# A change to a kernel

A Trainium2 kernel in raw Bass for eight cores. Each change is traced through the code before it is run; then its result is given, and at the end why.

## The inputs

The reference program's inputs, by name, type and shape, before any split over the cores:

~~~text
L0_attn_hidden_states: float32 [4, 4096, 1024]
L0_attn_Wqkv_kernel: float32 [1024, 3072]
L0_attn_Wqkv_bias: float32 [3072]
L0_attn_Wo_kernel: float32 [1024, 1024]
L0_attn_Wo_bias: float32 [1024]
L0_attn_rope_cache: float32 [256, 32, 2]
L0_ffn_W_r: float32 [1024, 1024]
L0_ffn_W_k: float32 [1024, 1024]
L0_ffn_W_v: float32 [1024, 1024]
L0_ffn_mu_r: float32 [1024]
L0_ffn_mu_k: float32 [1024]
~~~

## The kernel

This version passes the check below. Parts that the changes do not touch are left out, as marked.

~~~python
import numpy as np
import ml_dtypes
import concourse.bass as bass
import concourse.mybir as mybir
from concourse.bass_utils import run_bass_kernel_spmd
from contextlib import ExitStack
F32 = mybir.dt.float32
F16 = mybir.dt.float16
BF16 = mybir.dt.bfloat16
AF = mybir.ActivationFunctionType
ALU = mybir.AluOpType
AX = mybir.AxisListType
AP = bass.AP
NH, HD, DM = 16, 64, 1024
NT = 18
FIRST, LAST = 2, 17
GROUPS = {1: [[0, 1], [2, 3, 4, 5], [6, 7, 8, 9], [10, 11, 12, 13], [14, 15, 16, 17]],
          3: [[2, 3], [4, 5], [6, 7], [8, 9, 10, 11], [12, 13, 14, 15], [16, 17]]}
BLOCKS = {1: ["k0", "r0", "k1", "v0", "r1", "v1", "k2", "r2", "v2", "k3", "r3", "v3", "k4", "r4", "v4"],
          3: ["k0", "r0", "v0", "k1", "r1", "v1", "k2", "r2", "v2", "k3", "r3", "v3", "k4", "r4", "v4", "k5", "r5", "v5"]}
PAIRS = {st: [(g, tl[2 * i:2 * i + 2], 256 * i) for g, tl in enumerate(GROUPS[st]) for i in range(len(tl) // 2)]
         for st in GROUPS}
PAIRS_TO = {st: [sum(1 for p in PAIRS[st] if p[0] <= g) for g in range(len(GROUPS[st]))] for st in GROUPS}
def in_steps(st, g):
    return st == 3 and g == 0
# ... lines 26 to 28 left out
        n, kn = 0, {"k": 0, "r": 0, "v": 0}
# ... lines 30 to 41 left out
UN, UK = units_of_ffn()
ORDER_KIND = {st: [None] * sum(1 for key in UN if key[0] == st) for st in GROUPS}
for _key, _n in UN.items():
    ORDER_KIND[_key[0]][_n] = _key
LN_LIST = [(1, t) for t in range(NT)] + [(2, t) for t in range(8)] + [(2, "H")] + [(2, t) for t in range(8, NT)]
LN_LIST += [(3, t) for t in range(FIRST, LAST + 1)]
LN = {key: n for n, key in enumerate(LN_LIST)}
BY_ACT = [(3, t) for t in range(4, 8)]
PE_TRANSPOSED = 6
def tp_of(key):
    n = LN[key]
    if n < PE_TRANSPOSED:
        return "tev", n + 1
    if key == (2, "H"):
        return "hw", 16
    before = sum(1 for m in range(PE_TRANSPOSED, n + 1) if m % 2 == n % 2 and LN_LIST[m] != (2, "H"))
    return f"tp{n % 2}", 16 * before
def slot(ph, t):
    return t % 8 if ph == 1 else (t + 2) % 8
APART = (6, 7, 8, 9)
STAY = 14
def slot_counts(plan):
    count, at = [0] * 8, {}
    for ph, t in plan:
        count[slot(ph, t)] += 16
        at[ph, t] = count[slot(ph, t)]
    return at
BY_POOL = [(2, t) for t in range(NT)] + [(3, t) for t in range(FIRST, APART[0])]
LD = slot_counts([(1, t) for t in range(NT)] + [(3, t) for t in range(APART[-1] + 1, STAY)])
LD.update(slot_counts(BY_POOL))
LD.update({(3, t): 16 for t in APART})
STO = slot_counts([(1, t) for t in range(NT)] + [(3, t) for t in range(FIRST, LAST + 1) if t not in APART])
STO.update(slot_counts([(2, t) for t in range(FIRST, STAY)]))
STO.update({(3, t): 16 for t in APART})
def ld_sem(ph, t):
    if ph == 3 and t in APART:
        return f"ldz{t}"
    return f"{'ldg' if (ph, t) in BY_POOL else 'ld'}{slot(ph, t)}"
def sto_sem(ph, t):
    if ph == 3 and t in APART:
        return f"stz{t}"
    return f"{'stg' if ph == 2 else 'sto'}{slot(ph, t)}"
STEPS = 22
FILL = {}
for _j in range(8):
    FILL[(18, 2 + _j) if _j < 6 else (19, _j - 6)] = ("fk", _j)
for _j in range(4):
    FILL[19, 2 + _j] = ("fr", (_j // 2, _j % 2))
for _j, _at in enumerate([(20, 3), (20, 5), (21, 2), (21, 3)]):
    FILL[_at] = ("fv", (_j // 2, _j % 2))
APPLY_AT = {(18, 5): 4, (19, 3): 5, (20, 1): 6, (20, 7): 7}
def units_at(t, n):
    own = []
    if t < NT:
        own += [("k", 0), ("k", 1)]
        if t >= 1:
            own += [("q", 0), ("q", 1)]
        own += [("v", 0), ("v", 1)]
    ahead = 4 if t == 4 else 0
    if n < 0:
        return own[:ahead]
    u = own[ahead + n:ahead + n + 1]
    if (t, n) in FILL:
        u = u + [FILL[t, n]]
    if n >= 6 and t == 4:
        u = u + [("b", n - 6)]
    if n >= 6 and 1 <= t - 4 <= LAST:
        u = u + [("o", n - 6)]
    return u
U2, EA, EO = {}, {}, {}
# ... lines 112 to 122 left out
STEP_OF = {(key[1][1], key[2]): key for key in U2_LIST if key[1][0] == "f"}
def made(st, kind, g, s):
    if in_steps(st, g):
        return "mu", U2[STEP_OF[kind, s]] + 1
    first = sum(1 for key in UK if key[:3] == (st, kind, 0)) if st == 3 else 0
    return f"m{kind}_{st}", UK[st, kind, g, s] - first + 1
def left(st, kind, g, s):
    if in_steps(st, g):
        return ("eo", EO[STEP_OF[kind, s]]) if kind == "v" else ("ea", EA[STEP_OF[kind, s]])
    return f"e{kind}_{st}", made(st, kind, g, s)[1]
def kv_slot(t):
    return 5 if t == 1 else t % 5
def window(i):
    return [0, 1, 2] if i == 1 else [i - 1, i, i + 1 if i < LAST else 1]
def build_nc():
# ... lines 138 to 143 left out
    wo_d = dt("wo", [DM, DM], F32, kind="ExternalInput").ap()
# ... lines 145 to 158 left out
    sb = lambda n, s, d: st.enter_context(nc.sbuf_tensor(n, s, d))
# ... lines 160 to 163 left out
    def shared(name, others):
        with ExitStack() as s0:
            tiles = [s0.enter_context(nc.sbuf_tensor(*o)) for o in others]
        return [sb(name, [128, 8, DM], F16)] + tiles
    wo_sb, th1 = shared("wo_sb", [("th1", [128, 4, DM], F32)])
    with ExitStack() as s0:
        s0.enter_context(nc.sbuf_tensor("th3_low", [128, 2, DM], F32))
        lnf30 = s0.enter_context(nc.sbuf_tensor("lnf30", [128, 8, 272], F16))
    wq_sb, th3 = shared("wq_sb", [("th3", [128, 4, DM], F32)])
    wka_sb, xk30, xr30 = shared("wka_sb", [("xk30", [128, 8, 512], F16), ("xr30", [128, 8, 512], F16)])
    wva_sb, xk31, xr31 = shared("wva_sb", [("xk31", [128, 8, 512], F16), ("xr31", [128, 8, 512], F16)])
    FFN_W = dict(k=wk_sb, r=wr_sb, v=wv_sb)
    ATT_W = dict(q=wq_sb, k=wka_sb, v=wva_sb, o=wo_sb)
# ... lines 177 to 181 left out
    negmu = sb("negmu", [128, 16], F32)
# ... lines 183 to 190 left out
    kq = sb("kq", [128, NT + 1, 2], F32)
    cb = sb("cb", [128, NT], F32)
# ... lines 193 to 197 left out
    FFN_TILES = [("lnf", [128, 2, 8, 272], F16), ("d_fm", [128, 8, 256], F16), ("t_sb", [128, 2, 512], F32),
# ... lines 199 to 201 left out
    ATT_TILES = [("ln2fm", [128, 2, 8, 128], F16), ("bqk", [128, 2 * DM], F16), ("k_tm", [128, DM], F16),
# ... lines 203 to 212 left out
    with ExitStack() as s3:
        for n, s, d in FFN3_TILES:
            ffn3[n] = s3.enter_context(nc.sbuf_tensor(n, s, d))
    with ExitStack() as s1:
        for n, s, d in FFN_TILES:
            ffn[n] = s1.enter_context(nc.sbuf_tensor(n, s, d))
    with ExitStack() as s2:
        for n, s, d in ATT_TILES:
            att[n] = s2.enter_context(nc.sbuf_tensor(n, s, d))
    pj = st.enter_context(nc.psum_tensor("pj", [128, 2, 512], F32))
    pv = st.enter_context(nc.psum_tensor("pv", [128, 2, 512], F32))
    sc = st.enter_context(nc.psum_tensor("sc", [128, 2, 1024], F32))
    def bank(st_, n):
        b = (n + (4 if st_ == 3 else 0)) % 8
        if b < 2:
            return pj[:, b, :]
        if b < 4:
            return pv[:, b - 2, :]
        return sc[:, (b - 4) // 2, 512 * (b % 2):512 * (b % 2) + 512]
# ... lines 232 to 234 left out
    names += [f"{n}{t}" for n in ("ldz", "stz") for t in APART]
    for stg in (1, 3):
        names += [f"{n}_{stg}" for n in ("pc", "mxk", "mxr", "mk", "mr", "mv", "ek", "er", "sq", "ev", "rd")]
    names += ["mu", "ea", "eo", "kb", "qb", "rk", "rq", "sqk", "sqq", "one", "kn", "qn", "nw", "nr", "kq", "cb", "zero",
              "tk", "tq", "ta", "score", "exp", "gate", "pvd", "nm"]
    S = {n: st.enter_context(nc.semaphore(n)) for n in names}
    xtile = lambda ph, t: ffn3[f"x3{t}"][:, :] if ph == 3 and t in APART else xs_sb[:, slot(ph, t), :]
    xkb = {1: [ffn["xk0"], ffn["xk1"]], 3: [xk30, xk31]}
    xrb = {1: [ffn["xr0"], ffn["xr1"]], 3: [xr30, xr31]}
    thb = {1: th1, 3: th3}
    d_fm, t_sb = ffn["d_fm"], ffn["t_sb"]
    tsb = {1: t_sb, 3: ffn3["t3"]}
    def kf_of(stg, g):
        if stg == 1:
            return [ffn["kf0"], ffn["kf1"]][g % 2][:, :, :]
        if len(GROUPS[3][g]) == 2:
            return xkb[3][g % 2][:, :, 256:512]
        return (ffn3["kf3a"] if g == 3 else ffn3["kf3b"])[:, :, :]
    def lnf_of(stg, p, off, dims):
        if stg == 3 and p == 0:
            return AP(lnf30, off, [[8 * 272, 128]] + dims)
        return AP(ffn["lnf"] if stg == 1 else ffn3["lnf3"], (p % 2) * 8 * 272 + off, [[2 * 8 * 272, 128]] + dims)
    def d_of(stg, p):
        if stg == 1:
            return d_fm[:, :, :]
        if p == 0:
            return xr30[:, :, 256:512]
        return (ffn3["d3a"] if p % 2 == 1 else ffn3["d3b"])[:, :, :]
    bo_in = att["attn_tm"][0:1, 0, :]
    def gpsimd_program(g):
        own = [0]
        def step(inst):
            own[0] += 1
            return inst.then_inc(S["pl"], 1)
        def weights(dst, src, cols, sem, lo=0, n=DM):
            g.dma_start(dst[:, :, lo:lo + n],
                        AP(src.tensor, cols + lo, [[src.shape[1], 128], [128 * src.shape[1], 8], [1, n]])
                        ).then_inc(S[sem], 16)
        def rstd(n):
            s = n % 4
            g.wait_ge(S["stt"], n + 1)
            step(g.tensor_scalar(mv[:, s, 2:3], mv[:, s, 1:2], 1e-5, None, ALU.add))
            g.wait_ge(S["pl"], own[0])
            if LN_LIST[n] in BY_ACT:
                step(g.tensor_tensor(mv[:, s, 3:4], mv[:, s, 2:3], consts[:, 0:1], ALU.pow))
                g.wait_ge(S["pl"], own[0])
                g.tensor_scalar(mv[:, s, 2:3], mv[:, s, 0:1], mv[:, s, 3:4], -1.0, ALU.mult, ALU.mult
                                ).then_inc(S["rs"], 1)
            else:
                g.tensor_tensor(mv[:, s, 3:4], mv[:, s, 2:3], consts[:, 0:1], ALU.pow).then_inc(S["rs"], 1)
        def chunk(dst, src, cols, c, sem):
            g.dma_start(dst[:, c, :], AP(src.tensor, c * 128 * src.shape[1] + cols, [[src.shape[1], 128], [1, DM]])
                        ).then_inc(S[sem], 16)
        def load(ph, t):
            src = xscr[t * 128:(t + 1) * 128, :]
            if ph == 3:
                g.wait_ge(S[sto_sem(2, t)], STO[2, t])
            g.dma_start(xtile(ph, t), src).then_inc(S[ld_sem(ph, t)], 16)
        g.wait_ge(S["ld0"], 16)
        g.wait_ge(S["ld1"], 16)
# ... lines 295 to 317 left out
                else:
                    chunk(wq_sb, wqkv_d, 0, c - 16, "wq")
            done = upto
        for t in range(4):
            g.wait_ge(S[sto_sem(1, t + 10)], STO[1, t + 10])
            g.wait_ge(S[sto_sem(1, t)], STO[1, t])
            load(2, t)
# ... lines 325 to 333 left out
        def stabiliser(i):
            a, b, c = window(i)
            g.wait_ge(S["kq"], i + 2)
            step(g.tensor_scalar(cbt[:, 0:1], kq[:, a, 0:1], kq[:, b, 0:1], kq[:, c, 0:1], ALU.max, ALU.max))
            g.wait_ge(S["pl"], own[0])
            step(g.tensor_tensor(cbt[:, 1:2], cbt[:, 0:1], kq[:, i + 1, 1:2], ALU.mult))
            g.wait_ge(S["pl"], own[0])
            step(g.tensor_tensor(cbt[:, 0:1], cbt[:, 1:2], consts[:, 1:2], ALU.pow))
            g.wait_ge(S["pl"], own[0])
            g.tensor_scalar(cb[:, i:i + 1], cbt[:, 0:1], -0.125, None, ALU.mult).then_inc(S["cb"], 1)
        for t in range(STEPS):
            if t == 6:
                rstd(LN[2, "H"])
            if t + 2 < NT:
# ... lines 348 to 356 left out
            if FIRST <= t - 5 < STAY:
                j = t - 5
                g.wait_ge(S["eo"], EO[t - 1, "o", 1])
                g.dma_start(xscr[j * 128:(j + 1) * 128, :], xtile(2, j)).then_inc(S[sto_sem(2, j)], 16)
            if 1 <= t <= 4:
                for c in (2 * t - 2, 2 * t - 1):
                    chunk(wo_sb, wo_d, 0, c, "wo")
            if t == 4:
                g.wait_ge(S["ap"], LN[2, 0] + 1)
                load(2, 8)
            if t == 18:
                g.wait_ge(S["rq"], NT - 1)
                g.wait_ge(S["qn"], NT - 1)
                load(3, 6)
                rstd(LN[3, 4])
            if t == 19:
                rstd(LN[3, 5])
                g.wait_ge(S["score"], 8 * 15)
                load(3, 7)
                load(3, 8)
                g.wait_ge(S["pvd"], 8 * 15)
                load(3, 9)
                rstd(LN[3, 6])
            if t == 20:
                rstd(LN[3, 7])
            if t == 6:
                g.wait_ge(S["ap"], LN[2, "H"] + 1)
                load(2, 9)
            if 10 <= t + 3 < NT:
# ... lines 386 to 389 left out
                load(3, t - 13)
            if 1 <= t - 2 <= LAST:
                stabiliser(t - 2)
        for u in range(8, LAST + 1):
            rstd(LN[3, u])
        for sn in ("wk0", "wk1", "wr0", "wr1", "wv"):
            g.wait_ge(S[sn], 16)
        for sn in ("wq", "wka", "wva", "wo"):
            g.wait_ge(S[sn], 128)
    def sync_program(y):
        def load(ph, t):
            src = x0_d if ph == 1 else xscr
            y.dma_start(xtile(ph, t), src[t * 128:(t + 1) * 128, :]).then_inc(S[ld_sem(ph, t)], 16)
        def ffn_transpose(stg, t):
            p = next(i for i, pr in enumerate(PAIRS[stg]) if t in pr[1])
            o = 16 + 128 * PAIRS[stg][p][1].index(t)
            y.wait_ge(S["ap"], LN[stg, t] + 1)
            if p >= 2:
                y.wait_ge(S[f"mxr_{stg}"], p - 1)
                y.wait_ge(S[f"pc_{stg}"], p)
            y.dma_start(lnf_of(stg, p, o, [[272, 8], [1, 128]]), ln_tm[:, LN[stg, t] % 2, :], transpose=True
                        ).then_inc(S[tp_of((stg, t))[0]], 16)
        def ffn_store(stg, t):
            g = next(i for i, tl in enumerate(GROUPS[stg]) if t in tl)
            y.wait_ge(S[f"rd_{stg}"], UK[stg, "v", g, (GROUPS[stg][g].index(t), 1)] + 1)
            dst = xscr[t * 128:(t + 1) * 128, :] if stg == 1 else out_d[(t - FIRST) * 128:(t - FIRST + 1) * 128, :]
            y.dma_start(dst, xtile(stg, t)).then_inc(S[sto_sem(stg, t)], 16)
        def load_after_store(ph, t):
            y.wait_ge(S[sto_sem(ph, t - 8)], STO[ph, t - 8])
            if ph == 3:
                y.wait_ge(S[sto_sem(2, t)], STO[2, t])
            load(ph, t)
# ... lines 422 to 444 left out
        def ln2_transpose(t):
            y.wait_ge(S["ap"], LN[2, t] + 1)
            y.wait_ge(S["mu"], U2[t - 2, "v", 1] + 1)
            y.dma_start(att["ln2fm"][:, t % 2, :, :], ln_tm[:, LN[2, t] % 2, :], transpose=True
                        ).then_inc(S[tp_of((2, t))[0]], 16)
# ... lines 450 to 505 left out
    def transposed(a, t):
        p = t // 2
        a.wait_ge(S["tpe"], t + 1)
        if p == 2:
            a.wait_ge(S["mxr_1"], 1)
            a.wait_ge(S["pc_1"], 2)
        a.activation(lnf_of(1, p, 16 + 128 * (t % 2), [[272, 8], [1, 128]]),
                     sc[:, t % 2, :].rearrange("p (c n) -> p c n", c=8), AF.Copy).then_inc(S["tev"], 1)
    def ffn_act(a, stg):
        for b in BLOCKS[stg]:
# ... lines 516 to 525 left out
            if kind == "k":
                kf = kf_of(stg, g)
                for j in range(8):
                    a.wait_ge(S[f"mk_{stg}"], made(stg, "k", g, j)[1])
                    if j == 0 and g >= 2:
                        sem, val = made(stg, "v", g - 2, (len(GROUPS[stg][g - 2]) - 1, 1))
                        a.wait_ge(S[sem], val)
                    a.activation(kf[:, j, 0:n], bank(stg, UN[stg, "k", g, j])[:, 0:n], AF.Relu
                                 ).then_inc(S[f"ek_{stg}"], 1)
                    if j >= 2 and j % 2 == 0:
                        a.wait_ge(S[f"ek_{stg}"], left(stg, "k", g, j - 1)[1])
                        a.activation(kf[:, j - 2:j, 0:n], kf[:, j - 2:j, 0:n], AF.Square
                                     ).then_inc(S[f"sq_{stg}"], 1)
                a.wait_ge(S[f"ek_{stg}"], left(stg, "k", g, 7)[1])
                a.activation(kf[:, 6:8, 0:n], kf[:, 6:8, 0:n], AF.Square).then_inc(S[f"sq_{stg}"], 1)
            elif kind == "r":
                for i in range(len(GROUPS[stg][g])):
                    for js in range(2):
                        a.wait_ge(S[f"mr_{stg}"], made(stg, "r", g, (i, js))[1])
                        if g >= 1 and i == 0 and js == 0:
                            sem, val = left(stg, "v", g - 1, (len(GROUPS[stg][g - 1]) - 1, 1))
                            a.wait_ge(S[sem], val)
                        a.activation(thb[stg][:, i, 512 * js:512 * (js + 1)], bank(stg, UN[stg, "r", g, (i, js)]),
                                     AF.Tanh, scale=0.5).then_inc(S[f"er_{stg}"], 1)
    def apply_by_act(a, t):
        n = LN[3, t]
        a.wait_ge(S["rs"], n + 1)
        a.wait_ge(S["ap"], n)
        sem, val = tp_of(LN_LIST[n - 2])
        a.wait_ge(S[sem], val)
        a.activation(ln_tm[:, n % 2, :], xtile(3, t), AF.Identity, bias=mv[:, n % 4, 2:3], scale=mv[:, n % 4, 3:4]
                     ).then_inc(S["ap"], 1)
    def scalar_program(a):
        def load(t):
            a.dma_start(xtile(1, t), x0_d[t * 128:(t + 1) * 128, :]).then_inc(S[ld_sem(1, t)], 16)
# ... lines 561 to 571 left out
        for t in range(STEPS):
            i = t - 3
            for n in range(-1, 8):
                if n >= 0 and 1 <= i <= LAST:
                    p = 8 * (i - 1) + n
                    a.wait_ge(S["score"], p + 1)
                    if n == 0:
                        a.wait_ge(S["cb"], i)
                    if p >= 3:
                        a.wait_ge(S["pvd"], p - 2)
                    a.activation(att["probs"][:, p % 3, :].rearrange("p (e k) -> p e k", e=2),
                                 AP(sc, (p % 2) * 1024, [[2048, 128], [512, 2], [1, 384]]), AF.Exp,
                                 bias=cb[:, i:i + 1], scale=0.125).then_inc(S["exp"], 1)
                for name, js in units_at(t, n):
                    if name in ("b", "o", "fv"):
# ... lines 587 to 631 left out
    own = [0]
    def step(inst):
        own[0] += 1
        return inst.then_inc(S["dve"], 1)
    def stats(v, key):
        n = LN[key]
        ph, t = key
        if t == "H":
            v.wait_ge(S["eo"], EO[5, "o", 1])
            x = xtile(2, 1)
        elif ph == 3 and t >= STAY:
            v.wait_ge(S["eo"], EO[t + 4, "o", 1])
            x = xtile(ph, t)
        else:
            v.wait_ge(S[ld_sem(ph, t)], LD[ph, t])
            x = xtile(ph, t)
        for h in range(2):
            step(v.bn_stats(bns[:, n % 2, 6 * h:6 * h + 6], x[:, 512 * h:512 * (h + 1)]))
        v.wait_ge(S["dve"], own[0])
        v.bn_aggr(mv[:, n % 4, 0:2], bns[:, n % 2, :]).then_inc(S["stt"], 1)
    def apply(v, key):
        n = LN[key]
        x = xtile(2, 1) if key[1] == "H" else xtile(*key)
        v.wait_ge(S["rs"], n + 1)
        if n >= 2:
            sem, val = tp_of(LN_LIST[n - 2])
            v.wait_ge(S[sem], val)
        if n >= 1 and LN_LIST[n - 1] in BY_ACT:
            v.wait_ge(S["ap"], n)
        v.tensor_scalar(ln_tm[:, n % 2, :], x, mv[:, n % 4, 0:1], mv[:, n % 4, 3:4], ALU.subtract, ALU.mult
                        ).then_inc(S["ap"], 1)
    def mix_delta(v, stg, p):
        g, tl, o = PAIRS[stg][p]
        col = lnf_of(stg, p, 15, [[272, 8], [1, 1]])
        end = lnf_of(stg, p - 1, 271, [[272, 8], [1, 1]])
        if stg == 3 and p == 1:
            v.wait_ge(S["tk"], 16 * NT)
            v.wait_ge(S["tq"], 16 * (NT - 1))
        for t in tl:
            sem, val = tp_of((stg, t))
            v.wait_ge(S[sem], val)
        if stg == 1 and p == 0:
            v.memset(col, 0.0).then_inc(S["pc_1"], 1)
        elif stg == 3 and p == 0:
            v.wait_ge(S["hc"], 1)
            v.tensor_copy(col, AP(hcol, 0, [[8, 128], [1, 8], [1, 1]])).then_inc(S["pc_3"], 1)
        elif tl[0] == FIRST:
            v.wait_ge(S["cst"], 64)
            v.tensor_scalar(col, end, bsel_sb[:, 0:1], None, ALU.mult).then_inc(S[f"pc_{stg}"], 1)
        else:
            v.tensor_copy(col, end).then_inc(S[f"pc_{stg}"], 1)
        v.wait_ge(S[f"pc_{stg}"], p + 1)
        step(v.tensor_tensor(d_of(stg, p), lnf_of(stg, p, 16, [[272, 8], [1, 256]]),
                             lnf_of(stg, p, 15, [[272, 8], [1, 256]]), ALU.subtract))
    def mix_part(v, stg, p, which, lo, hi):
        g, tl, o = PAIRS[stg][p]
        dst = (xkb if which == "k" else xrb)[stg][g % 2]
        moff = 8 if which == "k" else 0
        if lo == 0:
            v.wait_ge(S["dve"], own[0])
            if g >= 2:
                sem, val = made(stg, which, g - 2, 7 if which == "k" else (len(GROUPS[stg][g - 2]) - 1, 1))
                v.wait_ge(S[sem], val)
            if stg == 3 and which == "k" and g >= 2 and o == 256 and len(GROUPS[stg][g - 2]) == 2:
                sem, val = made(stg, "v", g - 2, (1, 1))
                v.wait_ge(S[sem], val)
        d = d_of(stg, p)
        for c in range(lo, hi):
            inst = v.scalar_tensor_tensor(dst[:, c, o:o + 256], d[:, c, :], negmu[:, moff + c:moff + c + 1],
                                          lnf_of(stg, p, 272 * c + 16, [[1, 256]]), ALU.mult, ALU.add)
        if hi == 8:
            inst.then_inc(S[f"mx{which}_{stg}"], 1)
    def mix(v, stg, p):
        mix_delta(v, stg, p)
        mix_part(v, stg, p, "k", 0, 8)
        mix_part(v, stg, p, "r", 0, 8)
    def norm_pair(v, stg, a, b):
        stats(v, (stg, a))
        stats(v, (stg, b))
        apply(v, (stg, a))
        apply(v, (stg, b))
    def gated(v, stg, g, i, js):
        u = UK[stg, "v", g, (i, js)]
        for sem, val in (left(stg, "r", g, (i, js)), made(stg, "v", g, (i, js))):
            v.wait_ge(S[sem], val)
        if u >= 2:
            v.wait_ge(S[f"rd_{stg}"], u - 1)
        src = pj[:, U2[STEP_OF["v", (i, js)]] % 2, :] if in_steps(stg, g) else bank(stg, UN[stg, "v", g, (i, js)])
        v.scalar_tensor_tensor(tsb[stg][:, u % 2, :], thb[stg][:, i, 512 * js:512 * (js + 1)], 1.0, src,
                               ALU.add, ALU.mult).then_inc(S[left(stg, "v", g, (i, js))[0]], 1)
    def residual(v, stg, g, i, js):
        u = UK[stg, "v", g, (i, js)]
        x = xtile(stg, GROUPS[stg][g][i])[:, 512 * js:512 * (js + 1)]
        sem, val = left(stg, "v", g, (i, js))
        v.wait_ge(S[sem], val)
        v.scalar_tensor_tensor(x, tsb[stg][:, u % 2, :], 0.25, x, ALU.mult, ALU.add).then_inc(S[f"rd_{stg}"], 1)
    def v_block(v, stg, g):
        before = None
        for i in range(len(GROUPS[stg][g])):
            for js in range(2):
                gated(v, stg, g, i, js)
                if before is not None:
                    residual(v, stg, g, *before)
                before = (i, js)
        residual(v, stg, g, *before)
    def ffn_groups(v):
        G = GROUPS[1]
        for g in range(len(G)):
            v_block(v, 1, g)
            if g + 2 < len(G):
                tl = G[g + 2]
                for i in range(0, len(tl), 2):
                    norm_pair(v, 1, tl[i], tl[i + 1])
                for i in range(len(tl) // 2):
                    mix(v, 1, PAIRS_TO[1][g + 1] + i)
            if g == 3:
                norm_pair(v, 2, 0, 1)
    def vector_program(v):
        v.memset(consts[:, 0:1], -0.5)
        v.memset(knq[:, :, :], 0.0)
        v.memset(row0[:, :], 0.0).then_inc(S["one"], 1)
        v.wait_ge(S["one"], 1)
        v.memset(row0[0:1, :], 1.0)
        v.memset(consts[:, 1:2], 0.5).then_inc(S["pre"], 1)
# ... lines 756 to 771 left out
        def gate(i, n):
            p = 8 * (i - 1) + n
            gi = 1 if i == FIRST else (2 if i == LAST else 0)
            edge = AP(att["probs"], (p % 3) * 768, [[3 * 768, 128], [256, 2], [384, 2], [1, 128]])
            msk = AP(gates_sb, gi * 256, [[768, 128], [128, 2], [0, 2], [1, 128]])
            v.wait_ge(S["exp"], p + 1)
            v.tensor_tensor(edge, edge, msk, ALU.mult).then_inc(S["gate"], 1)
        def norm(i, r):
            q = 4 * (i - 1) + r
            src = lambda off, w: AP(pv, (q % 2) * 512 + off, [[1024, 128], [65, 4], [1, w]])
            v.wait_ge(S["pvd"], 8 * (i - 1) + 2 * r + 2)
            step(v.tensor_scalar(zs[:, 0, :], src(64, 1), 1e-30, None, ALU.max))
            v.wait_ge(S["dve"], own[0])
            step(v.reciprocal(zs[:, 1, :], zs[:, 0, :]))
            v.wait_ge(S["dve"], own[0])
            if r == 0 and i >= 3:
                v.wait_ge(S["ta"], 16 * (i - 2))
            v.tensor_tensor(AP(att["attn_tm"], (i % 2) * DM + 256 * r, [[2 * DM, 128], [64, 4], [1, 64]]), src(0, 64),
                            AP(zs, 4, [[8, 128], [1, 4], [0, 64]]), ALU.mult).then_inc(S["nm"], 1)
# ... lines 791 to 793 left out
        def rope_products(t, src):
            par = 2 if t == 1 else t % 2
            step(v.tensor_tensor(heads(att["t1"], 0), heads(src, 0),
                                 AP(rt, par * 64, [[384, 128], [0, 8], [0, 2], [1, 64]]), ALU.mult))
            step(v.tensor_tensor(halves(att["t2"]), swapped(src),
                                 AP(rt, 192 + par * 64, [[384, 128], [0, 16], [32, 2], [1, 32]]), ALU.mult))
        def k_bias(t):
            v.wait_ge(S["ea"], EA[t, "k", 1])
            if t == 0:
                v.wait_ge(S["gb"], 16)
            v.tensor_tensor(att["k_tm"][:, :], att["k_tm"][:, :], att["bqk"][:, DM:2 * DM], ALU.add
                            ).then_inc(S["kb"], 1)
        def k_rope_a(t):
            v.wait_ge(S["kb"], t + 1)
            rope_products(t, att["k_tm"])
        def k_rope_b(t):
            v.wait_ge(S["dve"], own[0])
            if t >= 1:
                v.wait_ge(S["tk"], 16 * t)
            v.tensor_tensor(att["krot"][:, :], att["t1"][:, :], att["t2"][:, :], ALU.add).then_inc(S["rk"], 1)
        def q_bias(t):
            v.wait_ge(S["ea"], EA[t, "q", 1])
            v.tensor_tensor(att["q_tm"][:, :], att["q_tm"][:, :], att["bqk"][:, 0:DM], ALU.add
                            ).then_inc(S["qb"], 1)
        def q_rope_a(t):
            v.wait_ge(S["qb"], t)
            rope_products(t, att["q_tm"])
        def q_rope_b(t):
            v.wait_ge(S["dve"], own[0])
            if t >= 2:
                v.wait_ge(S["tq"], 16 * (t - 1))
            v.tensor_tensor(att["qrot"][:, :], att["t1"][:, :], att["t2"][:, :], ALU.add).then_inc(S["rq"], 1)
        def max_norm(src, dst, sem, ready, val):
            v.wait_ge(S[ready], val)
            step(v.tensor_reduce(nrm[:, :], src[:, :].rearrange("p (h d) -> p h d", h=NH), AX.X, ALU.add))
            v.wait_ge(S["dve"], own[0])
            v.tensor_reduce(dst, nrm[:, :], AX.X, ALU.max).then_inc(S[sem], 1)
        def spread_norms(t):
            v.wait_ge(S["nr"], 16 * (t + 1))
            v.tensor_reduce(kq[:, t, :], nall[:, :, :].rearrange("p k b -> p b k"), AX.X, ALU.max
                            ).then_inc(S["kq"], 1)
        def out_half(t, js):
            h = slice(512 * js, 512 * (js + 1))
            if t == 4:
                v.wait_ge(S["gc"], 32)
                v.wait_ge(S["mu"], U2[t, "b", js] + 1)
                v.tensor_tensor(att["bo16"][0:1, h], pj[0:1, U2[t, "b", js] % 2, :], bo_in[:, h], ALU.add
                                ).then_inc(S["eo"], 1)
            elif 1 <= t - 4 <= LAST:
                x = xtile(2, t - 4)[:, h]
                v.wait_ge(S["mu"], U2[t, "o", js] + 1)
                v.tensor_tensor(x, pj[:, U2[t, "o", js] % 2, :], x, ALU.add).then_inc(S["eo"], 1)
        def attended(i):
            return 1 <= i <= LAST
        for t in range(STEPS):
# ... lines 849 to 857 left out
            if t in (16, 17):
                stats(v, (3, t - 14))
            if t == 18:
                mix_part(v, 3, 0, "k", 0, 4)
            if t == 19:
                stats(v, (3, 5))
            if attended(i):
                gate(i, 1)
            if t + 2 < NT and t != 6:
                apply(v, (2, t + 2))
            if t in (16, 17):
                apply(v, (3, t - 14))
            if t == 18:
                mix_part(v, 3, 0, "k", 4, 8)
            if attended(i):
                gate(i, 2)
            if attended(i - 1):
                norm(i - 1, 3)
            if t < NT:
                k_bias(t)
                k_rope_a(t)
            if t == 18:
                stats(v, (3, 4))
            if attended(i):
                gate(i, 3)
            if t < NT:
                k_rope_b(t)
            if t == 6:
                apply(v, (2, t + 2))
            if t == 18:
                mix_part(v, 3, 0, "r", 0, 4)
            if t == 20:
                stats(v, (3, 7))
            if t == 21:
                residual(v, 3, 0, 0, 1)
                gated(v, 3, 0, 1, 0)
                gated(v, 3, 0, 1, 1)
            if attended(i):
                gate(i, 4)
                norm(i, 0)
            if t < NT:
                max_norm(att["sqn"], knq[:, t, 0:1], "kn", "sqk", t + 1)
            if 1 <= t < NT:
                q_bias(t)
            if t == 18:
                mix_part(v, 3, 0, "r", 4, 8)
            if t == 19:
                stats(v, (3, 6))
            if t == 20:
                gated(v, 3, 0, 0, 0)
            if attended(i):
                gate(i, 5)
            if 4 <= t <= NT + 1:
                spread_norms(t - 1)
            if 1 <= t < NT:
                q_rope_a(t)
# ... lines 914 to 916 left out
            if 1 <= t < NT:
                q_rope_b(t)
            if t == 20:
                gated(v, 3, 0, 0, 1)
                residual(v, 3, 0, 0, 0)
            out_half(t, 0)
            if attended(i):
                gate(i, 7)
            if 1 <= t < NT:
# ... lines 926 to 928 left out
                spread_norms(t - 1)
            if t == 17:
                mix_delta(v, 3, 0)
            if t == 19:
                mix_delta(v, 3, 1)
                mix_part(v, 3, 1, "k", 0, 8)
            if t == 5:
                stats(v, (2, "H"))
            if t == 9:
                v.wait_ge(S["hr"], 16)
                v.tensor_scalar(AP(hcol, 0, [[8, 128], [1, 8], [1, 1]]),
                                AP(hraw, 0, [[8, 128], [1, 8], [1, 1]]),
                                bsel_sb[:, 0:1], None, ALU.mult).then_inc(S["hc"], 1)
        residual(v, 3, 0, 1, 0)
        residual(v, 3, 0, 1, 1)
        mix_part(v, 3, 1, "r", 0, 8)
        mix(v, 3, 2)
        stats(v, (3, 8))
        stats(v, (3, 9))
# ... lines 948 to 968 left out
    def transpose(t, i):
        t.wait_ge(S["ap"], i + 1)
        if i == 0:
            t.wait_ge(S["idn"], 16)
        if i >= 2:
            t.wait_ge(S["tev"], i - 1)
        for c in range(8):
            last = t.matmul(sc[:, i % 2, 128 * c:128 * (c + 1)], ln_tm[:, i % 2, 128 * c:128 * (c + 1)], ident[:, :],
                            start=True, stop=True)
        last.then_inc(S["tpe"], 1)
    def ffn_pe(t, stg, lo=0, hi=None):
        for b in BLOCKS[stg]:
            kind, g = b[0], int(b[1:])
            if in_steps(stg, g):
                continue
            tl = GROUPS[stg][g]
            n = 128 * len(tl)
            subs = range(8) if kind == "k" else [(i, js) for i in range(len(tl)) for js in range(2)]
            if stg == 1 and b == "k0":
                for i in range(4):
                    transpose(t, i)
            if stg == 1 and b == "r0":
                t.wait_ge(S["ek_1"], 8)
                for i in range(4, PE_TRANSPOSED):
                    transpose(t, i)
            for s in subs:
                u = UN[stg, kind, g, s]
                if u < lo or hi is not None and u >= hi:
                    continue
                first = s in (0, (0, 0))
                if kind == "k" and first:
                    t.wait_ge(S[f"mxk_{stg}"], PAIRS_TO[stg][g])
                if kind == "r" and first:
                    t.wait_ge(S[f"mxr_{stg}"], PAIRS_TO[stg][g])
                if kind == "v" and first:
                    t.wait_ge(S[f"sq_{stg}"], 4 * (g + 1))
                if g == 0 and stg == 1 and kind == "k" and s in (0, 4):
                    t.wait_ge(S["wk0" if s == 0 else "wk1"], 16)
                if g == 0 and stg == 1 and kind == "r" and s in ((0, 0), (0, 1)):
                    t.wait_ge(S["wr0" if s == (0, 0) else "wr1"], 16)
                if g == 0 and stg == 1 and kind == "v" and first:
                    t.wait_ge(S["wv"], 16)
                if stg == 1 and 4 <= u < 8:
                    t.wait_ge(S["tev"], 4)
                if stg == 1 and 12 <= u < 16:
                    t.wait_ge(S["tev"], PE_TRANSPOSED)
                if u >= 8:
                    sem, val = left(*ORDER_KIND[stg][u - 8])
                    t.wait_ge(S[sem], val)
                elif stg == 3 and u < 4:
                    t.wait_ge(S["exp"], 8 * LAST)
                elif stg == 3 and u < 6:
                    t.wait_ge(S["eo"], EO[21, "o", u - 4])
                elif stg == 3:
                    t.wait_ge(S["nm"], 4 * LAST)
                ps = bank(stg, u)
                for c in range(8):
                    if kind == "k":
                        last = t.matmul(ps[:, 0:n], wk_sb[:, c, 128 * s:128 * (s + 1)], xkb[stg][g % 2][:, c, 0:n],
                                        start=(c == 0), stop=(c == 7))
                    else:
                        i, js = s
                        src = xrb[stg][g % 2] if kind == "r" else kf_of(stg, g)
                        last = t.matmul(ps, src[:, c, 128 * i:128 * (i + 1)],
                                        FFN_W[kind][:, c, 512 * js:512 * (js + 1)],
                                        start=(c == 0), stop=(c == 7))
                last.then_inc(S[f"m{kind}_{stg}"], 1)
    def tensor_program(t):
        ffn_pe(t, 1)
        def scores(i, n):
            p = 8 * (i - 1) + n
            if n == 0:
                t.wait_ge(S["tk"], 16 * min(i + 2, NT))
                t.wait_ge(S["tq"], 16 * i)
            if p >= 2:
                t.wait_ge(S["exp"], p - 1)
            for ci, w in enumerate(window(i)):
                for e in range(2):
                    h = slice(64 * e, 64 * e + 64)
                    last = t.matmul(sc[:, p % 2, 512 * e + 128 * ci:512 * e + 128 * (ci + 1)],
                                    att["kT"][h, kv_slot(w), n, :], att["qT"][h, i % 4, n, :], start=True, stop=True)
            last.then_inc(S["score"], 1)
        def values(i, n):
            p = 8 * (i - 1) + n
            q = p // 2
            t.wait_ge(S["gate"], p + 1)
            if n == 0:
                t.wait_ge(S["ea"], EA[min(i + 1, LAST), "v", 1])
            if n % 2 == 0 and q >= 2:
                t.wait_ge(S["nm"], q - 1)
            for e in range(2):
                h = 2 * n + e
                for ci, w in enumerate(window(i)):
                    last = t.matmul(pv[:, q % 2, 65 * (h % 4):65 * (h % 4) + 65],
                                    att["probs"][:, p % 3, 384 * e + 128 * ci:384 * e + 128 * (ci + 1)],
                                    att["vaug"][:, kv_slot(w), 65 * h:65 * h + 65],
                                    start=(ci == 0), stop=(ci == 2))
            last.then_inc(S["pvd"], 1)
        def unit(s, name, js):
            key = (s, name, js)
            u = U2[key]
            if s == 0 and js == 0:
                t.wait_ge(S["wka" if name == "k" else "wva"], 128)
            if s == 1 and name == "q" and js == 0:
                t.wait_ge(S["wq"], 128)
            if name == "k" and js == 0:
                sem, val = tp_of((2, s))
                t.wait_ge(S[sem], val)
            if name == "b" and js == 0:
                t.wait_ge(S["wo"], 128)
                t.wait_ge(S["gc"], 32)
            if name == "o" and js == 0:
                t.wait_ge(S["ta"], 16 * (s - 4))
                if s == 5:
                    t.wait_ge(S["eo"], EO[4, "b", 1])
            if u < 2:
                t.wait_ge(S["ev_1"], UK[1, "v", "all"])
            elif U2_LIST[u - 2][1] in ("b", "o", "fv"):
                t.wait_ge(S["eo"], EO[U2_LIST[u - 2]])
            else:
                t.wait_ge(S["ea"], EA[U2_LIST[u - 2]])
            ps = pj[:, u % 2, :]
            if name == "fk" and js == 0:
                t.wait_ge(S["mxk_3"], PAIRS_TO[3][0])
            if name == "fr" and js == (0, 0):
                t.wait_ge(S["mxr_3"], PAIRS_TO[3][0])
            if name == "fv" and js == (0, 0):
                t.wait_ge(S["sq_3"], 4)
            for c in range(8):
                if name == "fk":
                    last = t.matmul(ps[:, 0:256], wk_sb[:, c, 128 * js:128 * (js + 1)], xk30[:, c, 0:256],
                                    start=(c == 0), stop=(c == 7))
                    continue
                if name in ("fr", "fv"):
                    i, h = js
                    src = xr30[:, :, 0:256] if name == "fr" else kf_of(3, 0)
                    last = t.matmul(ps, src[:, c, 128 * i:128 * (i + 1)],
                                    FFN_W[name[1]][:, c, 512 * h:512 * (h + 1)], start=(c == 0), stop=(c == 7))
                    continue
                cols = slice(512 * js, 512 * (js + 1))
                if name == "b":
                    last = t.matmul(ps[0:1, :], att["bvt_sb"][:, c:c + 1], wo_sb[:, c, cols],
                                    start=(c == 0), stop=(c == 7))
                elif name == "o":
                    if c == 0:
                        t.matmul(ps, row0[:, :], att["bo16"][:, cols], start=True, stop=False)
                    last = t.matmul(ps, att["attnfm"][:, c, :], wo_sb[:, c, cols],
                                    start=False, stop=(c == 7))
                else:
                    last = t.matmul(ps, att["ln2fm"][:, s % 2, c, :], ATT_W[name][:, c, cols],
                                    start=(c == 0), stop=(c == 7))
            last.then_inc(S["mu"], 1)
        for s in range(STEPS):
            for n in range(-1, 8):
                if n >= 0 and 1 <= s - 3 <= LAST:
                    scores(s - 3, n)
                if s == STEPS - 1 and n == 5:
                    ffn_pe(t, 3, 0, 4)
                for name, js in units_at(s, n):
                    unit(s, name, js)
                p = 8 * (s - 4) + n - 2
                if n >= 0 and 0 <= p < 8 * LAST:
                    values(p // 8 + 1, p % 8)
        ffn_pe(t, 3, 4)
    with nc.Block() as block:
        @block.tensor
        def _(t):
            tensor_program(t)
        @block.vector
        def _(v):
            vector_program(v)
        @block.scalar
        def _(a):
            scalar_program(a)
        @block.gpsimd
        def _(g):
            gpsimd_program(g)
        @block.sync
        def _(y):
            sync_program(y)
# ... lines 1149 to 1154 left out
    wo = np.ascontiguousarray(inputs["L0_attn_Wo_kernel"], dtype=np.float32)
# ... lines 1156 to 1168 left out
    mu = np.concatenate([mu_r.reshape(8, 128).T, mu_k.reshape(8, 128).T], axis=1).copy()
# ... lines 1170 to 1198 left out
_NC_CACHE = None
def kernel(**inputs):
    global _NC_CACHE
    in_maps = host_prep(inputs)
    if _NC_CACHE is None:
        _NC_CACHE = build_nc()
    res = run_bass_kernel_spmd(_NC_CACHE, in_maps, core_ids=list(range(8)))
    out = np.empty((4, 4096, DM), np.float32)
    for core in range(8):
        b, h = core // 2, core % 2
        out[b, h * 2048:(h + 1) * 2048] = res.results[core]["out"]
    return out
~~~

## The check

Each version is built for the chip and then run in the instruction-level simulator with its race detector on. The run must end, and the outputs must be finite and agree with the reference within bounds. A version can fail by a data race, a semaphore race, a deadlock, NaN or inf, wrong values, a read of memory that it has not written, or a refusal by the build. The simulator fills memory that was never written with NaN and refuses most reads of bytes that still belong to an earlier tile.

## Change 1, to the kernel above

~~~diff
--- before.py
+++ after.py
@@ -84,11 +84,10 @@
 STEPS = 22
 FILL = {}
 for _j in range(8):
-    FILL[(18, 2 + _j) if _j < 6 else (19, _j - 6)] = ("fk", _j)
+    FILL[18 + _j // 4, (4 + _j) % 8] = ("fk", _j)
 for _j in range(4):
-    FILL[19, 2 + _j] = ("fr", (_j // 2, _j % 2))
-for _j, _at in enumerate([(20, 3), (20, 5), (21, 2), (21, 3)]):
-    FILL[_at] = ("fv", (_j // 2, _j % 2))
+    FILL[19, 4 + _j] = ("fr", (_j // 2, _j % 2))
+    FILL[20, 2 + _j] = ("fv", (_j // 2, _j % 2))
 APPLY_AT = {(18, 5): 4, (19, 3): 5, (20, 1): 6, (20, 7): 7}
 def units_at(t, n):
     own = []
@@ -213,6 +212,9 @@
     with ExitStack() as s3:
         for n, s, d in FFN3_TILES:
             ffn3[n] = s3.enter_context(nc.sbuf_tensor(n, s, d))
+    with ExitStack() as s4:
+        s4.enter_context(nc.sbuf_tensor("upto_xk1", [128, 12416], F32))
+        th14 = s4.enter_context(nc.sbuf_tensor("th14", [128, 4, DM], F32))
     with ExitStack() as s1:
         for n, s, d in FFN_TILES:
             ffn[n] = s1.enter_context(nc.sbuf_tensor(n, s, d))
@@ -223,7 +225,7 @@
     pv = st.enter_context(nc.psum_tensor("pv", [128, 2, 512], F32))
     sc = st.enter_context(nc.psum_tensor("sc", [128, 2, 1024], F32))
     def bank(st_, n):
-        b = (n + (4 if st_ == 3 else 0)) % 8
+        b = [4, 5, 6, 7, 2, 3, 0, 1][n % 8] if st_ == 3 else n % 8
         if b < 2:
             return pj[:, b, :]
         if b < 4:
@@ -235,13 +237,13 @@
     names += [f"{n}{t}" for n in ("ldz", "stz") for t in APART]
     for stg in (1, 3):
         names += [f"{n}_{stg}" for n in ("pc", "mxk", "mxr", "mk", "mr", "mv", "ek", "er", "sq", "ev", "rd")]
-    names += ["mu", "ea", "eo", "kb", "qb", "rk", "rq", "sqk", "sqq", "one", "kn", "qn", "nw", "nr", "kq", "cb", "zero",
+    names += ["df", "mu", "ea", "eo", "kb", "qb", "rk", "rq", "sqk", "sqq", "one", "kn", "qn", "nw", "nr", "kq", "cb", "zero",
               "tk", "tq", "ta", "score", "exp", "gate", "pvd", "nm"]
     S = {n: st.enter_context(nc.semaphore(n)) for n in names}
     xtile = lambda ph, t: ffn3[f"x3{t}"][:, :] if ph == 3 and t in APART else xs_sb[:, slot(ph, t), :]
     xkb = {1: [ffn["xk0"], ffn["xk1"]], 3: [xk30, xk31]}
     xrb = {1: [ffn["xr0"], ffn["xr1"]], 3: [xr30, xr31]}
-    thb = {1: th1, 3: th3}
+    th_of = lambda stg, g: th3 if stg == 3 else (th14 if g == 4 else th1)
     d_fm, t_sb = ffn["d_fm"], ffn["t_sb"]
     tsb = {1: t_sb, 3: ffn3["t3"]}
     def kf_of(stg, g):
@@ -318,6 +320,10 @@
                 else:
                     chunk(wq_sb, wqkv_d, 0, c - 16, "wq")
             done = upto
+        sem, val = left(1, "v", 3, (3, 1))
+        g.wait_ge(S[sem], val)
+        for c in range(8):
+            chunk(wo_sb, wo_d, 0, c, "wo")
         for t in range(4):
             g.wait_ge(S[sto_sem(1, t + 10)], STO[1, t + 10])
             g.wait_ge(S[sto_sem(1, t)], STO[1, t])
@@ -341,6 +347,17 @@
             step(g.tensor_tensor(cbt[:, 0:1], cbt[:, 1:2], consts[:, 1:2], ALU.pow))
             g.wait_ge(S["pl"], own[0])
             g.tensor_scalar(cb[:, i:i + 1], cbt[:, 0:1], -0.125, None, ALU.mult).then_inc(S["cb"], 1)
+        def mix_part(p, which, lo, hi):
+            dst = ((xk30, xk31) if which == "k" else (xr30, xr31))[p]
+            moff = 8 if which == "k" else 0
+            if lo == 0:
+                g.wait_ge(S["df"], p + 1)
+            d = d_of(3, p)
+            for c in range(lo, hi):
+                inst = g.scalar_tensor_tensor(dst[:, c, 0:256], d[:, c, :], negmu[:, moff + c:moff + c + 1],
+                                              lnf_of(3, p, 272 * c + 16, [[1, 256]]), ALU.mult, ALU.add)
+            if hi == 8:
+                inst.then_inc(S[f"mx{which}_3"], 1)
         for t in range(STEPS):
             if t == 6:
                 rstd(LN[2, "H"])
@@ -358,9 +375,6 @@
                 j = t - 5
                 g.wait_ge(S["eo"], EO[t - 1, "o", 1])
                 g.dma_start(xscr[j * 128:(j + 1) * 128, :], xtile(2, j)).then_inc(S[sto_sem(2, j)], 16)
-            if 1 <= t <= 4:
-                for c in (2 * t - 2, 2 * t - 1):
-                    chunk(wo_sb, wo_d, 0, c, "wo")
             if t == 4:
                 g.wait_ge(S["ap"], LN[2, 0] + 1)
                 load(2, 8)
@@ -369,6 +383,7 @@
                 g.wait_ge(S["qn"], NT - 1)
                 load(3, 6)
                 rstd(LN[3, 4])
+                mix_part(0, "r", 0, 4)
             if t == 19:
                 rstd(LN[3, 5])
                 g.wait_ge(S["score"], 8 * 15)
@@ -377,8 +392,6 @@
                 g.wait_ge(S["pvd"], 8 * 15)
                 load(3, 9)
                 rstd(LN[3, 6])
-            if t == 20:
-                rstd(LN[3, 7])
             if t == 6:
                 g.wait_ge(S["ap"], LN[2, "H"] + 1)
                 load(2, 9)
@@ -390,6 +403,12 @@
                 load(3, t - 13)
             if 1 <= t - 2 <= LAST:
                 stabiliser(t - 2)
+            if t == 18:
+                mix_part(0, "r", 4, 8)
+            if t == 20:
+                mix_part(1, "k", 0, 8)
+                rstd(LN[3, 7])
+                mix_part(1, "r", 0, 8)
         for u in range(8, LAST + 1):
             rstd(LN[3, u])
         for sn in ("wk0", "wk1", "wr0", "wr1", "wv"):
@@ -545,7 +564,7 @@
                         if g >= 1 and i == 0 and js == 0:
                             sem, val = left(stg, "v", g - 1, (len(GROUPS[stg][g - 1]) - 1, 1))
                             a.wait_ge(S[sem], val)
-                        a.activation(thb[stg][:, i, 512 * js:512 * (js + 1)], bank(stg, UN[stg, "r", g, (i, js)]),
+                        a.activation(th_of(stg, g)[:, i, 512 * js:512 * (js + 1)], bank(stg, UN[stg, "r", g, (i, js)]),
                                      AF.Tanh, scale=0.5).then_inc(S[f"er_{stg}"], 1)
     def apply_by_act(a, t):
         n = LN[3, t]
@@ -681,14 +700,23 @@
         else:
             v.tensor_copy(col, end).then_inc(S[f"pc_{stg}"], 1)
         v.wait_ge(S[f"pc_{stg}"], p + 1)
-        step(v.tensor_tensor(d_of(stg, p), lnf_of(stg, p, 16, [[272, 8], [1, 256]]),
-                             lnf_of(stg, p, 15, [[272, 8], [1, 256]]), ALU.subtract))
+        diff = v.tensor_tensor(d_of(stg, p), lnf_of(stg, p, 16, [[272, 8], [1, 256]]),
+                               lnf_of(stg, p, 15, [[272, 8], [1, 256]]), ALU.subtract)
+        if stg == 3 and p < 2:
+            diff.then_inc(S["df"], 1)
+        else:
+            step(diff)
     def mix_part(v, stg, p, which, lo, hi):
         g, tl, o = PAIRS[stg][p]
         dst = (xkb if which == "k" else xrb)[stg][g % 2]
         moff = 8 if which == "k" else 0
         if lo == 0:
-            v.wait_ge(S["dve"], own[0])
+            if stg == 3 and p < 2:
+                v.wait_ge(S["df"], p + 1)
+            else:
+                v.wait_ge(S["dve"], own[0])
+            if stg == 3 and p == 2:
+                v.wait_ge(S[f"mx{which}_3"], 2)
             if g >= 2:
                 sem, val = made(stg, which, g - 2, 7 if which == "k" else (len(GROUPS[stg][g - 2]) - 1, 1))
                 v.wait_ge(S[sem], val)
@@ -717,7 +745,7 @@
         if u >= 2:
             v.wait_ge(S[f"rd_{stg}"], u - 1)
         src = pj[:, U2[STEP_OF["v", (i, js)]] % 2, :] if in_steps(stg, g) else bank(stg, UN[stg, "v", g, (i, js)])
-        v.scalar_tensor_tensor(tsb[stg][:, u % 2, :], thb[stg][:, i, 512 * js:512 * (js + 1)], 1.0, src,
+        v.scalar_tensor_tensor(tsb[stg][:, u % 2, :], th_of(stg, g)[:, i, 512 * js:512 * (js + 1)], 1.0, src,
                                ALU.add, ALU.mult).then_inc(S[left(stg, "v", g, (i, js))[0]], 1)
     def residual(v, stg, g, i, js):
         u = UK[stg, "v", g, (i, js)]
@@ -858,9 +886,11 @@
             if t in (16, 17):
                 stats(v, (3, t - 14))
             if t == 18:
-                mix_part(v, 3, 0, "k", 0, 4)
+                mix_part(v, 3, 0, "k", 0, 2)
             if t == 19:
                 stats(v, (3, 5))
+            if t == 20:
+                mix_delta(v, 3, 1)
             if attended(i):
                 gate(i, 1)
             if t + 2 < NT and t != 6:
@@ -868,7 +898,7 @@
             if t in (16, 17):
                 apply(v, (3, t - 14))
             if t == 18:
-                mix_part(v, 3, 0, "k", 4, 8)
+                mix_part(v, 3, 0, "k", 2, 4)
             if attended(i):
                 gate(i, 2)
             if attended(i - 1):
@@ -877,7 +907,10 @@
                 k_bias(t)
                 k_rope_a(t)
             if t == 18:
+                mix_part(v, 3, 0, "k", 4, 6)
                 stats(v, (3, 4))
+            if t == 20:
+                stats(v, (3, 7))
             if attended(i):
                 gate(i, 3)
             if t < NT:
@@ -885,13 +918,10 @@
             if t == 6:
                 apply(v, (2, t + 2))
             if t == 18:
-                mix_part(v, 3, 0, "r", 0, 4)
-            if t == 20:
-                stats(v, (3, 7))
+                mix_part(v, 3, 0, "k", 6, 8)
             if t == 21:
-                residual(v, 3, 0, 0, 1)
-                gated(v, 3, 0, 1, 0)
-                gated(v, 3, 0, 1, 1)
+                residual(v, 3, 0, 1, 0)
+                residual(v, 3, 0, 1, 1)
             if attended(i):
                 gate(i, 4)
                 norm(i, 0)
@@ -899,8 +929,6 @@
                 max_norm(att["sqn"], knq[:, t, 0:1], "kn", "sqk", t + 1)
             if 1 <= t < NT:
                 q_bias(t)
-            if t == 18:
-                mix_part(v, 3, 0, "r", 4, 8)
             if t == 19:
                 stats(v, (3, 6))
             if t == 20:
@@ -919,6 +947,10 @@
             if t == 20:
                 gated(v, 3, 0, 0, 1)
                 residual(v, 3, 0, 0, 0)
+                gated(v, 3, 0, 1, 0)
+            if t == 20:
+                residual(v, 3, 0, 0, 1)
+                gated(v, 3, 0, 1, 1)
             out_half(t, 0)
             if attended(i):
                 gate(i, 7)
@@ -929,9 +961,6 @@
                 spread_norms(t - 1)
             if t == 17:
                 mix_delta(v, 3, 0)
-            if t == 19:
-                mix_delta(v, 3, 1)
-                mix_part(v, 3, 1, "k", 0, 8)
             if t == 5:
                 stats(v, (2, "H"))
             if t == 9:
@@ -939,9 +968,6 @@
                 v.tensor_scalar(AP(hcol, 0, [[8, 128], [1, 8], [1, 1]]),
                                 AP(hraw, 0, [[8, 128], [1, 8], [1, 1]]),
                                 bsel_sb[:, 0:1], None, ALU.mult).then_inc(S["hc"], 1)
-        residual(v, 3, 0, 1, 0)
-        residual(v, 3, 0, 1, 1)
-        mix_part(v, 3, 1, "r", 0, 8)
         mix(v, 3, 2)
         stats(v, (3, 8))
         stats(v, (3, 9))
@@ -1018,9 +1044,9 @@
                 elif stg == 3 and u < 4:
                     t.wait_ge(S["exp"], 8 * LAST)
                 elif stg == 3 and u < 6:
-                    t.wait_ge(S["eo"], EO[21, "o", u - 4])
+                    t.wait_ge(S["nm"], 4 * LAST)
                 elif stg == 3:
-                    t.wait_ge(S["nm"], 4 * LAST)
+                    t.wait_ge(S["eo"], EO[21, "o", u - 6])
                 ps = bank(stg, u)
                 for c in range(8):
                     if kind == "k":
@@ -1123,13 +1149,13 @@
                 if n >= 0 and 1 <= s - 3 <= LAST:
                     scores(s - 3, n)
                 if s == STEPS - 1 and n == 5:
-                    ffn_pe(t, 3, 0, 4)
+                    ffn_pe(t, 3, 0, 6)
                 for name, js in units_at(s, n):
                     unit(s, name, js)
                 p = 8 * (s - 4) + n - 2
                 if n >= 0 and 0 <= p < 8 * LAST:
                     values(p // 8 + 1, p % 8)
-        ffn_pe(t, 3, 4)
+        ffn_pe(t, 3, 6)
     with nc.Block() as block:
         @block.tensor
         def _(t):
~~~

### Trace

1. The diff in order.
- `FILL`: fk moves to (18,4)..(19,3), fr to (19,4)..(19,7), fv to (20,2)..(20,5). This changes U2 order, pj banks and the ea/eo/mu counts.
- New overlay `th14`, placed 49664 bytes into the stage region.
- `bank` for stage 3: units 4,5 go to pv and units 6,7 to pj.
- New semaphore `df`; `thb` becomes `th_of`.
- Pool loads all wo chunks after gated group 3, and the loads in steps 1 to 4 go.
- Pool gets `mix_part`: pair 0 r in step 18, pair 1 k and r in step 20. rstd(3,7) moves between the last two.
- Vector: `df` increments and waits, quartered mix k, mix_delta(3,1) in step 20, stats(3,7) earlier, gated (1,0) and (1,1) in step 20, residuals in step 21.
- PE: waits for units 4..7 of stage 3 change, and the split moves from 4 to 6.

2. FILL. `18 + _j // 4, (4 + _j) % 8` gives j0 (18,4), j3 (18,7), j4 (19,0), j7 (19,3). fr takes (19,4..7) and fv takes (20,2..5). No key collides. In step 20 the PE order is fv00 n2, fv01 n3, fv10 n4, fv11 n5, o0 n6, o1 n7.

3. th1, th14 and wo. wo_sb shares bytes with th1. Pool waits for `left(1, "v", 3, (3, 1))`, the last gated read of th1. Group 4 now uses th14, so that reuse is ordered. For th14, lnf 8704 + d_fm 4096 + t_sb 4096 + four tiles of 8192 make 49664; the tile order is left out. The tanh of r4 waits for gated group 3, so the odd group's xk1 and xr1 are idle. Which attention tiles are written there early lies in lines left out. Could the new Pool wait block? load(2,0) already waits for sto of tile 10, of group 3, and the Vector's block for group 3 needs no later Pool work. It does not block.

4. Stage 3 banks. Units 0..3 use sc after exp 136. Units 4,5 use pv after nm 68. Units 6,7 use pj 0 and 1 after o(21,0) and o(21,1). The U2 count is 36+34+36+2+34+16 = 158, so o(21,0) is number 156, bank 0, and o(21,1) is bank 1. The waits match the banks. The last values run at s=21, n=1, ahead of n=5, so norm(17,3) can supply nm 68.

5. Pool mixing. The operands are all in SBUF, which the Pool may reach. Whether the builder takes `scalar_tensor_tensor` on this engine the Trainium skill does not say. `df` 1 follows mix_delta(3,0) at the end of Vector step 17, after k_bias(17), so wka_sb is dead when xr30 is written. `df` 2 comes after gate(17,0), long after the v units of step 17, so wva_sb is dead too. negmu is reached after Vector work through `df`. Reads of lnf30 end before th3 rows 2,3 are first written by r3, which follows the mxr counts.

6. Could mxk_3 or mxr_3 be met by different increments? mxk_3: the Vector gives 1 in step 18, and the Pool gives 2 only after df 2, issued by the Vector later. For pair 2 the Vector waits `mx..._3` at 2 before adding 3. d3a is next rewritten for pair 3, after both waits. This is ordered.

7. Step 18. fk0 at (18,4) waits mxk_3 1. The Vector finishes k 6..8 after gate(15,3) and before gate(15,4). gate(15,3) needs score(15,3), issued at n=3. This closes.

8. Step 20, eo order. The Vector issues gated 00, 01, 10, 11, then out_half 0 and 1, as U2 does. gated(1,0) waits rd 1, just given by residual(0,0). gated(1,1) waits rd 2, given by residual(0,1). The t3 slots are safe.

9. Step 20, pj reuse on the PE. The unit waits `t.wait_ge(S["eo"], EO[U2_LIST[u - 2]])`. fv10 at n=4 waits for gated(0,0). The Vector does that after gate(17,4) and norm(17,0). score(17,4) leads n=4, and norm(17,0) needs values(17,1), p=129 = 128+n-2, so n=3. Both are already issued, and exp(17,4) needs pvd 130, also n=3. This one is met.

10. fv11 at n=5 waits for gated(0,1). Where is gated(0,1) on the Vector? It comes after gate(17,5), the three left-out lines 914 to 916, and q_rope_b. Printed gates are 1, 2, 3, 4, 5 and 7. Gate 0 fits the head lines left out. Is gate 6 before gated(0,1)? `gate` counts one increment per p in order, and `values` waits `gate` at p+1, so gate 6 belongs between gates 5 and 7. Every line in that interval is printed except 914 to 916, which stand ahead of gated(0,1).

11. Follow gate(17,6), p=134. It waits `exp` 135. The scalar engine's exp for p=134 waits `score` 135. The PE issues scores(17,6) at s=20, n=6. The loop runs `scores(s - 3, n)` and then the units of each n, so fv11 of n=5 precedes scores(17,6) on the in-order PE. The matmul for fv11 waits for gated(0,1), which stands behind gate(17,6). The cycle is PE, Vector, scalar, PE.

12. Can the eo value be reached another way? EO of fv01 counts gated(0,1) itself; the next eo sources, gated(1,0), gated(1,1) and out_half(20,0), come later on the same Vector queue. No other engine increments eo in the printed code. Before the change fv01 sat at n=5, and its successors were o0 at n=6, waiting for fv00, and o1 at n=7, after scores(17,6). There gated(0,1) behind gate 6 was reachable. Packing four fv units into n=2..5 removes that slack.

13. Remaining places. apply of tile 7 at (20,7) waits for Pool's rstd behind mix k, which needs df 2, issued before gate(17,1). stats(3,7) needs a load from step 19. Neither adds a cycle.

14. Weighing. Early tile writes over th14 and the Pool opcode are open but only possible faults. The cycle in step 20 holds on every schedule: PE fv11 waits for eo, the Vector waits at gate(17,6) for exp, and the scalar engine waits for a score queued behind fv11. The forecast is that the run stops in step 20. One unseen link is the place of gate 6, fixed by the gates on either side.

Verdict before the run: it deadlocks (chance of passing: 5 in 100).

### Result

The version was refused by the build.

~~~text
ValueError: I-9765: Engine Pool is invalid for TensorScalarPtr instruction. Must be DVE. A scalar_tensor_tensor runs only on the Vector engine (DVE), and the compiler refuses the program. Use nc.vector.scalar_tensor_tensor
  line 1169, in build_nc: @block.gpsimd
  line 1171, in _: gpsimd_program(g)
  line 386, in gpsimd_program: mix_part(0, "r", 0, 4)
  line 357, in mix_part: inst = g.scalar_tensor_tensor(dst[:, c, 0:256], d[:, c, :], negmu[:, moff + c:moff + c + 1],
~~~

## Trying a fix

The message names the Pool instruction `g.scalar_tensor_tensor(dst[:, c, 0:256], ...)`, reached from `mix_part(0, "r", 0, 4)`: it runs only on the Vector engine. Change 1 added it; step 5 of the trace left the question open. The Pool may still mix with `tensor_scalar`, already used there with pointer scalars (`mv`, `kq`), and `tensor_tensor`. The sum reads the product, so it needs a wait on `pl`. Moving the work back would undo the change. The build stopped before the cycle of steps 9 to 12: fv11 at (20, 5) waits for gated(0, 1), which the Vector reaches likely behind gate(17, 6), whose score is issued at n=6. Placing fv at n=3..6 puts scores(17, 6) ahead of fv11 and leaves the order of units and counts unchanged.

~~~diff
--- before.py
+++ after.py
@@ -88,5 +88,5 @@
 for _j in range(4):
     FILL[19, 4 + _j] = ("fr", (_j // 2, _j % 2))
-    FILL[20, 2 + _j] = ("fv", (_j // 2, _j % 2))
+    FILL[20, 3 + _j] = ("fv", (_j // 2, _j % 2))
 APPLY_AT = {(18, 5): 4, (19, 3): 5, (20, 1): 6, (20, 7): 7}
 def units_at(t, n):
@@ -355,6 +355,9 @@
             d = d_of(3, p)
             for c in range(lo, hi):
-                inst = g.scalar_tensor_tensor(dst[:, c, 0:256], d[:, c, :], negmu[:, moff + c:moff + c + 1],
-                                              lnf_of(3, p, 272 * c + 16, [[1, 256]]), ALU.mult, ALU.add)
+                step(g.tensor_scalar(dst[:, c, 0:256], d[:, c, :], negmu[:, moff + c:moff + c + 1], None, ALU.mult))
+            g.wait_ge(S["pl"], own[0])
+            for c in range(lo, hi):
+                inst = g.tensor_tensor(dst[:, c, 0:256], dst[:, c, 0:256],
+                                       lnf_of(3, p, 272 * c + 16, [[1, 256]]), ALU.add)
             if hi == 8:
                 inst.then_inc(S[f"mx{which}_3"], 1)
~~~

Both Pool forms stand elsewhere in the kernel, and `pl` orders each sum after its product. The product is now rounded once more to F16 in `dst`, a small error. With fv at n=3..6, fv11 follows scores(17, 6) and values(17, 3), so the Vector can reach gated(0, 1); o0 and o1 still follow in order. Open risks are the bytes of `th14` against attention tiles written early, and waits in left-out lines. They keep the chance moderate. Chance of passing: 72 in 100.

The patched version passed the check.

The pass confirms that the build takes the product and the sum on the Pool, and that the F16 rounding of the product stays within bounds; it was not run on a chip. The patch cures the refusal and keeps the mixing on the Pool, at two instructions per chunk. The `FILL` hunk rests partly on left-out lines 914 to 916 and starts each fv unit one slot later. No run tested it alone.

## Why change 1 failed

The engine for an instruction is settled by its form, not only by where its operands lie: a `scalar_tensor_tensor`, whatever its two operations are, belongs to the Vector engine. That rule comes from the message. Before the change the formula stood only in the Vector engine's `mix_part`, and that choice protected it.

The second risk has its own rule. A PE unit must not wait for Vector work that itself needs scores queued later on the PE. Before the change fv01 was followed by o0 and o1 at n=6 and n=7, which left room for it. No run has shown that deadlock.

On a chip. The build refuses this version, so no program exists and nothing reaches a chip.

The trace in hindsight. Step 5 stood on the faulting line: it checked that the operands were in SBUF, then left the engine's acceptance open. Step 14 ranked that question beneath a deadlock, although a refusal by the build precedes any run. Its forecast that the run stops in step 20, and the verdict of a deadlock, missed the result, since no run took place. The printed code gave a warning: every Pool compute call before the change is `tensor_scalar` or `tensor_tensor`, while every `scalar_tensor_tensor` is on `v`. That warns without proving the rule.

The cycle of steps 10 to 12 was never run. Its argument holds if gate 6 lies in the omitted lines between gates 5 and 7, as the ordered `gate` counts imply. The patched version does not have it: fv11 stands at n=6, behind `scores(17, 6)`, and its wait for gated(0, 1) can be met. The pass agrees with a second fault there but does not prove one.

To carry over. When a compute instruction moves to another engine, check that the engine accepts that exact instruction, apart from whether it can reach the memory. A `scalar_tensor_tensor` is refused on Pool and must run on the Vector engine; the formula itself may stay on Pool as a `tensor_scalar` and a `tensor_tensor`, with a wait between them.
